# A change to a kernel

A Trainium2 kernel in raw Bass. Each change is traced through the code before it is run; then its result is given, and at the end why.

## The inputs

From the reference program:

~~~python
kernel_name = 'mk_cond_resid_d4_seqx_r4_663d24'
~~~

The reference program's inputs, by name, type and shape:

~~~text
x: float32 [32, 64, 512]
itok_B_0_7: int32 [32]
fside_8xS_0: float32 [8, 64]
itok_B_0_6: int32 [32]
itok_B_1_198: int32 [32]
L0_cond_weights: float32 [8, 64, 64]
L1_cond_Wg: float32 [512, 2048]
L1_cond_Wu: float32 [512, 2048]
L1_cond_Wd: float32 [2048, 512]
L1_cond_Ag: float32 [8, 512, 16]
L1_cond_Bg: float32 [8, 16, 2048]
L1_cond_Au: float32 [8, 512, 16]
L1_cond_Bu: float32 [8, 16, 2048]
L1_cond_Ad: float32 [8, 2048, 16]
L1_cond_Bd: float32 [8, 16, 512]
L2_cond_W: float32 [512, 512]
L2_cond_A: float32 [8, 16, 512]
L2_cond_Bm: float32 [8, 512, 16]
L2_cond_scalings: float32 [8]
L3_cond_weights: float32 [200, 64, 64]
~~~

## The kernel

This version passes the check below. Parts that the changes do not touch are left out, as marked.

~~~python
import concourse.bass as bass
from concourse import mybir
from contextlib import ExitStack
def conditioned_residual_stack(nc, x, idx_a, bias0, idx_b, idx_c, w0, wg, wu, wd, ag, bg, au, bu, ad, bd,
                               w2, a2, b2, scal2, w3, out):
    f32, r32, i32 = mybir.dt.float32, mybir.dt.float32r, mybir.dt.int32
    u32 = mybir.dt.uint32
    ALU = mybir.AluOpType
    ACT = mybir.ActivationFunctionType
    X = mybir.AxisListType.X
    SAMPLES, POS, FEAT = x.shape
    HIDDEN = wg.shape[1]
    ADAPTERS, _, RANK = ag.shape
    P = 128
    PAIRS = SAMPLES // 2
    GP = 4
    GROUPS = PAIRS // GP
    TOK = GP * P
    KT = FEAT // P
    FT = HIDDEN // P
    SLOTS = ADAPTERS * RANK
    T = GROUPS * FT
# ... lines 23 to 27 left out
    ds, ts = bass.ds, bass.ts
    ctx = ExitStack()
    with ctx:
        def sb(name, shape, dt=f32, stack=ctx):
            return stack.enter_context(nc.sbuf_tensor(name, shape, dt))
        def sem(name):
            return ctx.enter_context(nc.semaphore(name))
        bank = [ctx.enter_context(nc.psum_tensor(f"bank{i}", [P, 512], f32)) for i in range(8)]
        X1 = sb("X1", [P, PAIRS, FEAT])
        ident = sb("ident", [P, P])
# ... lines 38 to 47 stand in the diff
        DN = FEAT + SLOTS
        DMAS = 6
        stage = [sb(f"stage{s}", [P, GU + DN], f32, early) for s in range(2)]
        gu = [sb(f"gu{s}", [P, 2, 2, KT + 1, P], r32, early) for s in range(2)]
        s_wload = [sem(f"s_wload{s}") for s in range(2)]
        s_guh, s_gul, s_up = sem("s_guh"), sem("s_gul"), sem("s_up")
        def later(n, least):
            return not isinstance(n, int) or n >= least
        def load_weights(eng, f, s):
            g2 = stage[s][:, 0:GU].rearrange("p (j k f) -> p j k f", j=2, k=KT + 1)
            cols = ds(f * P, P)
            for j, (w, b) in enumerate(((wg, bg_rows), (wu, bu_rows))):
                eng.dma_start(g2[:, j, 0:KT, :], w.rearrange("(k p) f -> p k f", p=P)[:, :, cols]).then_inc(s_wload[s], 16)
                eng.dma_start(g2[:, j, KT, :], b[:, cols]).then_inc(s_wload[s], 16)
            eng.dma_start(stage[s][:, GU:GU + FEAT], wd[cols, :]).then_inc(s_wload[s], 16)
        def load_ad(eng, f, s):
            eng.dma_start(stage[s][:, GU + FEAT:GU + DN], ad_raw[:, ds(f, 1), :]).then_inc(s_wload[s], 16)
        def gu_high(act, t, s, n):
            act.wait_ge(s_wload[s], 16 * DMAS * (n + 1))
            if later(t, 2):
                act.wait_ge(s_up, t - 1)
            nc.scalar.activation(gu[s][:, 0, :, :, :].rearrange("p j k f -> p (j k f)"),
                                 stage[s][:, 0:GU], ACT.Copy).then_inc(s_guh, 1)
        def gu_low(dve, t, s):
            dve.wait_ge(s_guh, t + 1)
# ... lines 73 to 100 stand in the diff
        s_zero, s_tabh, s_tabl = sem("s_zero"), sem("s_tabh"), sem("s_tabl")
        s_xload = [sem(f"s_xload{p}") for p in range(GP)]
        s_xrest = sem("s_xrest")
        s_xkept = [sem(f"s_xkept{s}") for s in range(2)]
        s_w0 = [sem(f"s_w0_{s}") for s in range(2)]
        s_w3 = sem("s_w3")
# ... lines 107 to 113 stand in the diff
                for n, v in enumerate((idx_a, idx_b, idx_c)):
# ... lines 115 to 131 stand in the diff
            def _(pool):
                nc.gpsimd.iota(row_i[:, 0:1], [[0, 1]], base=0, channel_multiplier=1).then_inc(s_consts, 1)
                nc.gpsimd.iota(lane[:, :], [[0, PAIRS]], base=0, channel_multiplier=1).then_inc(s_consts, 1)
                nc.gpsimd.iota(napt[:, :], [[1, ADAPTERS]], base=0, channel_multiplier=0).then_inc(s_consts, 1)
                nc.gpsimd.memset(ident[:, :], 0.0).then_inc(s_pch, 1)
                pool.wait_ge(s_pch, 1)
# ... lines 138 to 155 left out
            def _(act):
                act.dma_start(scal[:, :], scal2.partition_broadcast(P)).then_inc(s_small, 16)
                with nc.allow_non_contiguous_dma(reason="512 values, once"):
                    for s in range(2):
                        act.dma_start(biasT[s * POS:(s + 1) * POS, :], bias0.rearrange("n d -> d n")).then_inc(s_small, 16)
                for j, a in enumerate((ag, au)):
# ... lines 162 to 167 stand in the diff
                    if later(p, 2):
                        act.wait_ge(s_l0, p - 1)
                    nc.scalar.activation(xh[s][:, 0, :], X1[:, ds(p, 1), :].rearrange("p a t -> p (a t)"), ACT.Copy).then_inc(s_xh, 1)
                    act.wait_ge(s_w0[s], 16 * (n + 1))
                    for h in range(2):
# ... lines 173 to 216 stand in the diff
                def link(ins):
                    chain[0] += 1
                    ins.then_inc(s_dch, 1)
                    dve.wait_ge(s_dch, chain[0])
                for s in range(2):
                    nc.vector.memset(w0bd[s][:, :, :].bitcast(f32), 0.0).then_inc(s_zero, 1)
# ... lines 223 to 236 left out
                def bias_and_masks():
# ... lines 238 to 253 left out
                def x_low(p, s):
                    dve.wait_ge(s_xh, p + 1)
                    nc.vector.tensor_tensor(xh[s][:, 1, :], X1[:, ds(p, 1), :].rearrange("p a t -> p (a t)"), xh[s][:, 0, :].bitcast(f32), ALU.subtract)
                    dve.wait_ge(s_w0h, p + 1)
                    for h in range(2):
                        rows = slice(h * POS, (h + 1) * POS)
# ... lines 260 to 466 stand in the diff
                                            ALU.subtract).then_inc(s_wdl, 1)
                def gated(t, s):
                    dve.wait_ge(s_up, t + 1)
                    dve.wait_ge(s_silu, t + 1)
                    nc.vector.tensor_tensor(hid[s][:, :], psUp[:, :], hid[s][:, :], ALU.mult).then_inc(s_hid, 1)
                def hid_low(t, s):
                    dve.wait_ge(s_hh, t + 1)
                    nc.vector.tensor_tensor(hs[s][:, 1, :], hid[s][:, :], hs[s][:, 0, :].bitcast(f32),
                                            ALU.subtract).then_inc(s_hl, 1)
# ... lines 476 to 484 left out
                def x2(g):
                    dve.wait_ge(s_lb, g + 1)
                    for j in range(GP):
                        dst = X1[:, ds(GP * g + j, 1), :].rearrange("p a f -> p (a f)")
                        last = nc.vector.tensor_tensor(dst, psD[j][:, :], dst, ALU.add)
                    last.then_inc(s_x2, 1)
                def step(t, s):
                    gu_low(dve, t, s)
# ... lines 493 to 512 stand in the diff
                def table_low(n):
                    dve.wait_ge(s_th, n + 1)
                    nc.vector.tensor_tensor(tab[n][0][:, 1, :], tab_bank[n][:, :], tab[n][0][:, 0, :].bitcast(f32),
                                            ALU.subtract).then_inc(s_tl, 1)
                for n in range(3):
                    table_low(n)
                ud_mask(GROUPS - 1)
                for n in range(3, TABS):
                    table_low(n)
# ... lines 522 to 543 stand in the diff
                    for j in range(GP):
                        for n, (a, b) in enumerate(((0, 0), (0, 1), (1, 0))):
                            nc.tensor.matmul(psD[j][:, :], hs[s][:, a, j * P:(j + 1) * P], wds[s][:, b, 0:FEAT],
                                             start=(first and n == 0), stop=False)
                    for n, (a, b) in enumerate(((0, 0), (0, 1), (1, 0))):
                        last = nc.tensor.matmul(psUd[:, :], wds[s][:, a, FEAT:DN], hs[s][:, b, :],
                                                start=(first and n == 0), stop=(final and n == 2))
                    last.then_inc(s_down, 1)
                def lora_down(g):
                    pe.wait_ge(s_udl, g + 1)
                    for j in range(GP):
                        for n, (a, b) in enumerate(((0, 0), (0, 1), (1, 0))):
# ... lines 556 to 585 stand in the diff
                        last = nc.tensor.transpose(tab_bank[n][:, k * P:(k + 1) * P], tab[n][1][k], ident[:, :])
                    last.then_inc(s_tt, 1)
                table(0)
                pe.wait_ge(s_silu, T)
                table(1)
                pe.wait_ge(s_tl, 1)
                table(2)
                down(T - 1, 1, final=True)
                pe.wait_ge(s_tl, 3)
# ... lines 595 to 601 stand in the diff
        x2s = [sb(f"x2s{s}", [P, 2, FEAT]) for s in range(2)]
        x2t = [sb(f"x2t{s}", [P, 2, KT, DUO], r32) for s in range(2)]
        u2 = sb("u2", [P, DUO])
        u2s = sb("u2s", [P, 2, DUO], r32)
        x3 = [[sb(f"x3_{s}_{q}", [P, FEAT]) for q in range(2)] for s in range(2)]
# ... lines 607 to 616 left out
        with nc.Block() as block:
            @block.sync
            def _(sp):
                def load(d, s):
                    sp.dma_start(x2s[s][:, :, :], X1[:, ds(2 * d, 2), :]).then_inc(c_x2[s], 16)
# ... lines 622 to 641 left out
            def _(act):
                def xt_high(d, s):
                    for q in range(2):
                        act.wait_ge(c_tr, 2 * d + q + 1)
                        if later(d, 2) and q == 0:
                            act.wait_ge(c_l2, 2 * d - 2)
                        nc.scalar.activation(x2t[s][:, 0, :, q * P:(q + 1) * P],
                                             pT[q][:, :].rearrange("p (k t) -> p k t", k=KT), ACT.Copy).then_inc(c_xh, 1)
                def u_high(d):
                    act.wait_ge(c_um, d + 1)
                    if later(d, 1):
                        act.wait_ge(c_l2, 2 * d)
                    nc.scalar.activation(u2s[:, 0, :], u2[:, :], ACT.Copy).then_inc(c_uh, 1)
                def x3_high(d, s):
                    for q in range(2):
# ... lines 657 to 660 left out
                        for h in range(2):
                            rows = slice(h * POS, (h + 1) * POS)
                            last = nc.scalar.activation(w3bd[q][rows, 0, rows], w3raw[rows, ds(2 * d + q, 1), :], ACT.Copy)
# ... lines 664 to 681 left out
            def _(dve):
                for q in range(2):
                    nc.vector.memset(w3bd[q][:, :, :].bitcast(f32), 0.0).then_inc(c_zero, 1)
                def xt_low(d, s):
                    for q in range(2):
                        dve.wait_ge(c_xh, 2 * d + q + 1)
                        nc.vector.tensor_tensor(x2t[s][:, 1, :, q * P:(q + 1) * P],
                                                pT[q][:, :].rearrange("p (k t) -> p k t", k=KT),
                                                x2t[s][:, 0, :, q * P:(q + 1) * P].bitcast(f32), ALU.subtract).then_inc(c_xl, 1)
                def u_mask(d):
# ... lines 692 to 747 left out
                def transposes(d, s, n):
                    pe.wait_ge(c_x2[s], 16 * (n + 1))
                    for q in range(2):
                        if later(d, 1):
                            pe.wait_ge(c_xl, 2 * d + q - 1)
                        for k in range(KT):
                            last = nc.tensor.transpose(pT[q][:, k * P:(k + 1) * P], x2s[s][:, q, k * P:(k + 1) * P], ident[:, :])
                        last.then_inc(c_tr, 1)
# ... lines 756 to 816 left out
def kernel(**inputs):
# ... lines 818 to 823 left out
    for name in _INS:
        a = _np.ascontiguousarray(inputs[name])
        arrays[f"in_{name}_dram"] = a
        args.append(nc.dram_tensor(f"in_{name}_dram", a.shape, _mybir.dt.from_np(a.dtype), kind="ExternalInput").ap())
    for i, (shape, dtype) in enumerate(_OUTS):
        dt = _mybir.dt.from_np(_np.dtype(dtype))
        args.append(nc.dram_tensor(f"out_{i}_dram", shape, dt, kind="ExternalOutput").ap())
# ... lines 831 to 833 left out
~~~

## The check

Each version is built for the chip and then run in the instruction-level simulator with its race detector on. The run must end, and the outputs must be finite and agree with the reference within bounds. A version can fail by a data race, a semaphore race, a deadlock, NaN or inf, wrong values, a read of memory that it has not written, or a refusal by the build. The simulator fills memory that was never written with NaN and refuses most reads of bytes that still belong to an earlier tile.

## Change 1, to the kernel above

~~~diff
--- before.py
+++ after.py
@@ -38,10 +38,12 @@
         mask1 = sb("mask1", [P, SAMPLES])
         mask2 = sb("mask2", [P, SAMPLES])
         w3raw = sb("w3raw", [P, PAIRS, POS])
-        XT = sb("XT", [P, 2, KT, PAIRS * P], r32)
+        assert GROUPS == 4
+        XT = sb("XT", [P, 2, KT, 2 * TOK], r32)
+        AGU = sb("AGU", [P, 2, 2, KT, SLOTS], r32)
         early = ExitStack()
         ctx.enter_context(early)
-        UT = sb("UT", [P, 2, 2, PAIRS * P], r32, early)
+        UT = sb("UT", [P, 2, 2, 2 * TOK], r32, early)
         ad_raw = sb("ad_raw", [P, FT, SLOTS], f32, early)
         BDS = sb("BDS", [P, 2, FEAT], r32, early)
         GU = 2 * (KT + 1) * P
@@ -73,28 +75,26 @@
             nc.vector.tensor_tensor(gu[s][:, 1, :, :, :].rearrange("p j k f -> p (j k f)"), stage[s][:, 0:GU],
                                     gu[s][:, 0, :, :, :].rearrange("p j k f -> p (j k f)").bitcast(f32),
                                     ALU.subtract).then_inc(s_gul, 1)
-        pa = ExitStack()
-        idx = sb("idx", [P, 3, SAMPLES], i32, pa)
-        idxf = sb("idxf", [P, 3, SAMPLES], f32, pa)
-        row_i = sb("row_i", [P, 2], i32, pa)
-        row_n = sb("row_n", [P, 1], f32, pa)
-        lane = sb("lane", [P, PAIRS], i32, pa)
-        offs = sb("offs", [P, 2, PAIRS], i32, pa)
-        scal = sb("scal", [P, ADAPTERS], f32, pa)
-        srow = sb("srow", [P, 1], f32, pa)
-        biasT = sb("biasT", [P, ADAPTERS], f32, pa)
-        napt = sb("napt", [P, ADAPTERS], i32, pa)
-        naptf = sb("naptf", [P, ADAPTERS], f32, pa)
-        beq = sb("beq", [P, PAIRS, ADAPTERS], f32, pa)
-        bias = sb("bias", [P, PAIRS], f32, pa)
-        agu_raw = sb("agu_raw", [P, 2, KT, SLOTS], f32, pa)
-        AGU = sb("AGU", [P, 2, 2, KT, SLOTS], r32, pa)
-        bd_raw = sb("bd_raw", [P, FEAT], f32, pa)
-        w0raw = sb("w0raw", [P, PAIRS, POS], f32, pa)
-        w0bd = [sb(f"w0bd{s}", [P, 2, P], r32, pa) for s in range(2)]
-        xh = [sb(f"xh{s}", [P, 2, FEAT], r32, pa) for s in range(2)]
-        x1s = [sb(f"x1s{s}", [P, FEAT], f32, pa) for s in range(2)]
-        ut = [sb(f"ut{j}", [P, TOK], f32, pa) for j in range(2)]
+        idx = sb("idx", [P, 3, SAMPLES], i32, early)
+        idxf = sb("idxf", [P, 3, SAMPLES], f32, early)
+        row_i = sb("row_i", [P, 2], i32, early)
+        row_n = sb("row_n", [P, 1], f32, early)
+        lane = sb("lane", [P, PAIRS], i32, early)
+        offs = sb("offs", [P, 2, PAIRS], i32, early)
+        scal = sb("scal", [P, ADAPTERS], f32, early)
+        srow = sb("srow", [P, 1], f32, early)
+        biasT = sb("biasT", [P, ADAPTERS], f32, early)
+        napt = sb("napt", [P, ADAPTERS], i32, early)
+        naptf = sb("naptf", [P, ADAPTERS], f32, early)
+        beq = sb("beq", [P, PAIRS, ADAPTERS], f32, early)
+        bias = sb("bias", [P, PAIRS], f32, early)
+        agu_raw = sb("agu_raw", [P, 2, KT, SLOTS], f32, early)
+        bd_raw = sb("bd_raw", [P, FEAT], f32, early)
+        w0raw = sb("w0raw", [P, PAIRS, POS], f32, early)
+        w0bd = [sb(f"w0bd{s}", [P, 2, P], r32, early) for s in range(2)]
+        xh = [sb(f"xh{s}", [P, 2, FEAT], r32, early) for s in range(2)]
+        x1s = [sb(f"x1s{s}", [P, FEAT], f32, early) for s in range(2)]
+        ut = [sb(f"ut{j}", [P, TOK], f32, early) for j in range(2)]
         s_idx, s_small, s_tab, s_tab2, s_dch, s_pch = (sem(n) for n in
             ("s_idx", "s_small", "s_tab", "s_tab2", "s_dch", "s_pch"))
         s_consts, s_ident, s_offs = sem("s_consts"), sem("s_ident"), sem("s_offs")
@@ -107,7 +107,30 @@
         s_xh, s_w0h, s_xsplit, s_l0, s_x1 = sem("s_xh"), sem("s_w0h"), sem("s_xsplit"), sem("s_l0"), sem("s_x1")
         s_tr, s_xth, s_xtl, s_u, s_um, s_uh, s_ul = (sem(n) for n in
             ("s_tr", "s_xth", "s_xtl", "s_u", "s_um", "s_uh", "s_ul"))
-        psL0, psT, psU = bank[0:2], bank[2:4], bank[4:6]
+        psL0, psT, psU, psA = bank[2:4], bank[4:6], bank[6:8], bank[7]
+        wds = [sb(f"wds{s}", [P, 2, DN], r32, early) for s in range(2)]
+        hid = [sb(f"hid{s}", [P, TOK], f32, early) for s in range(2)]
+        hs = [sb(f"hs{s}", [P, 2, TOK], r32, early) for s in range(2)]
+        udc = sb("udc", [P, TOK], f32, early)
+        uds = sb("uds", [P, 2, TOK], r32, early)
+        psG, psUp, psD, psUd = bank[0], bank[1], bank[2:6], bank[6]
+        s_wdh, s_wdl = sem("s_wdh"), sem("s_wdl")
+        s_gate, s_silu, s_hid, s_hh, s_hl, s_down = (sem(n) for n in
+            ("s_gate", "s_silu", "s_hid", "s_hh", "s_hl", "s_down"))
+        s_tt, s_th, s_tl = sem("s_tt"), sem("s_th"), sem("s_tl")
+        w2_raw = sb("w2_raw", [P, KT, FEAT], f32, early)
+        a2_raw = sb("a2_raw", [P, FEAT], f32, early)
+        b2_raw = sb("b2_raw", [P, KT, SLOTS], f32, early)
+        W2T = XT[:, :, :, 0:FEAT]
+        A2T = AGU[:, :, 0, :, :]
+        B2T = AGU[:, :, 1, :, :].rearrange("p a k f -> p a (k f)")
+        TABS = KT + 2
+        tab = [(W2T[:, :, n, :], [w2_raw[:, k, n * P:(n + 1) * P] for k in range(KT)]) for n in range(KT)]
+        tab.append((A2T.rearrange("p a k f -> p a (k f)"), [a2_raw[:, k * P:(k + 1) * P] for k in range(KT)]))
+        tab.append((B2T, [b2_raw[:, k, :] for k in range(KT)]))
+        tab_bank = [bank[7], bank[0], bank[7], bank[0], bank[1], bank[7]]
+        assert TOK == FEAT
+        s_udm, s_udh, s_udl, s_lb, s_x2 = (sem(n) for n in ("s_udm", "s_udh", "s_udl", "s_lb", "s_x2"))
         with nc.Block() as block:
             @block.sync
             def _(sp):
@@ -115,17 +138,49 @@
                     sp.dma_start(idx[:, n, :], v.partition_broadcast(P)).then_inc(s_idx, 16)
                 for p in range(GP):
                     sp.dma_start(X1[:, p, :], x_pairs[p * P:(p + 1) * P, :]).then_inc(s_xload[p], 16)
+                for s in range(2):
+                    load_weights(sp, s, s)
                 for g in range(1, GROUPS):
                     sp.dma_start(X1[:, g * GP:(g + 1) * GP, :],
                                  x_pairs[g * TOK:(g + 1) * TOK, :].rearrange("(a p) t -> p a t", p=P)).then_inc(s_xrest, 16)
-                for s in range(2):
-                    load_weights(sp, s, s)
                 def keep(p, s):
                     sp.wait_ge(s_x1, p + 1)
                     sp.dma_start(X1[:, ds(p, 1), :], x1s[s][:, :]).then_inc(s_xkept[s], 16)
-                with sp.Fori(0, PAIRS // 2) as i:
+                def load(t, f, s):
+                    sp.wait_ge(s_wdl, t - 1)
+                    sp.wait_ge(s_gul, t - 1)
+                    load_weights(sp, f, s)
+                    load_ad(sp, f, s)
+                def inner(t0, p0=None):
+                    if p0 is None:
+                        with sp.Fori(1, FT // 2) as i:
+                            for s in range(2):
+                                load(t0 + 2 * i + s, 2 * i + s, s)
+                        return
+                    load(t0 + 2, 2, 0)
+                    with sp.Fori(0, GP // 2) as i:
+                        for s in range(2):
+                            load(t0 + 3 + 2 * i + s, 3 + 2 * i + s, 1 - s)
+                            keep(p0 + 2 * i + s, s)
+                    load(t0 + GP + 3, GP + 3, 1)
+                    with sp.Fori(GP // 2 + 2, FT // 2) as i:
+                        for s in range(2):
+                            load(t0 + 2 * i + s, 2 * i + s, s)
+                keep(0, 0)
+                keep(1, 1)
+                sp.wait_ge(s_tab2, 16 * (ADAPTERS + 1))
+                for s in range(2):
+                    load_ad(sp, s, s)
+                keep(2, 0)
+                keep(3, 1)
+                inner(0, GP)
+                with sp.Fori(1, GROUPS - 1) as g:
                     for s in range(2):
-                        keep(2 * i + s, s)
+                        load(FT * g + s, s, s)
+                    inner(FT * g, GP * g + GP)
+                for s in range(2):
+                    load(FT * (GROUPS - 1) + s, s, s)
+                inner(FT * (GROUPS - 1))
                 for s in range(2):
                     sp.wait_ge(s_xkept[s], 16 * PAIRS // 2)
             @block.gpsimd
@@ -162,6 +217,10 @@
                     for k in range(KT):
                         act.dma_start(agu_raw[:, j, k, :].rearrange("p (n r) -> p n r", n=ADAPTERS),
                                       a[:, k * P:(k + 1) * P, :].rearrange("n p r -> p n r")).then_inc(s_tab, 16)
+                for n in range(ADAPTERS):
+                    act.dma_start(ad_raw[:, :, n * RANK:(n + 1) * RANK],
+                                  ad[n].rearrange("(k p) r -> p k r", p=P)).then_inc(s_tab2, 16)
+                act.dma_start(bd_raw[:, :], bd.rearrange("n r f -> (n r) f")).then_inc(s_tab2, 16)
                 def x_high(p, s, n):
                     if not later(p, GP):
                         act.wait_ge(s_xload[p], 16)
@@ -173,44 +232,102 @@
                         last = nc.scalar.activation(w0bd[s][h * POS:(h + 1) * POS, 0, h * POS:(h + 1) * POS],
                                                     w0raw[h * POS:(h + 1) * POS, ds(p, 1), :], ACT.Copy)
                     last.then_inc(s_w0h, 1)
-                def xt_high(p, s):
+                def xt_high(p, col, bank):
                     act.wait_ge(s_tr, p + 1)
-                    nc.scalar.activation(XT[:, 0, :, ds(p * P, P)],
-                                         psT[s][:, :].rearrange("p (k t) -> p k t", k=KT), ACT.Copy).then_inc(s_xth, 1)
-                def u_high(g, j):
+                    nc.scalar.activation(XT[:, 0, :, ds(col, P)],
+                                         bank[:, :].rearrange("p (k t) -> p k t", k=KT), ACT.Copy).then_inc(s_xth, 1)
+                def u_high(g, c, j):
                     act.wait_ge(s_um, 2 * g + j + 1)
-                    nc.scalar.activation(UT[:, j, 0, ds(g * TOK, TOK)], ut[j][:, :], ACT.Copy).then_inc(s_uh, 1)
+                    nc.scalar.activation(UT[:, j, 0, ds(c, TOK)], ut[j][:, :], ACT.Copy).then_inc(s_uh, 1)
+                def wd_high(t, s):
+                    if later(t, 2):
+                        act.wait_ge(s_down, t - 1)
+                    nc.scalar.activation(wds[s][:, 0, :], stage[s][:, GU:GU + DN], ACT.Copy).then_inc(s_wdh, 1)
+                def silu(t, s):
+                    act.wait_ge(s_gate, t + 1)
+                    if later(t, 2):
+                        act.wait_ge(s_hl, t - 1)
+                    nc.scalar.activation(hid[s][:, :], psG[:, :], ACT.Silu).then_inc(s_silu, 1)
+                def hid_high(t, s):
+                    act.wait_ge(s_hid, t + 1)
+                    if later(t, 2):
+                        act.wait_ge(s_down, t - 1)
+                    nc.scalar.activation(hs[s][:, 0, :], hid[s][:, :], ACT.Copy).then_inc(s_hh, 1)
+                def step(t, s, n):
+                    gu_high(act, t, s, n)
+                    wd_high(t - 1, 1 - s)
+                    silu(t - 1, 1 - s)
+                def ud_high(g):
+                    act.wait_ge(s_udm, g + 1)
+                    if later(g, 1):
+                        act.wait_ge(s_lb, g)
+                    nc.scalar.activation(uds[:, 0, :], udc[:, :], ACT.Copy).then_inc(s_udh, 1)
+                def inner(t0, n0, g=None, cn=None):
+                    def plain(i, s):
+                        step(t0 + 2 * i + s, s, n0 + i)
+                        hid_high(t0 + 2 * i + s - 1, 1 - s)
+                    if g is not None:
+                        with act.Fori(1, 1 + GP // 2) as i:
+                            for s in range(2):
+                                p = GP * g + 2 * i + s - 2
+                                x_high(p, s, GP // 2 * g + i - 1)
+                                plain(i, s)
+                                xt_high(p, cn + (2 * i + s - 2) * P, psA)
+                        for s in range(2):
+                            plain(1 + GP // 2, s)
+                            u_high(g, cn, s)
+                    with act.Fori(1 if g is None else 2 + GP // 2, FT // 2) as i:
+                        for s in range(2):
+                            plain(i, s)
                 act.wait_ge(s_zero, 2)
                 x_high(0, 0, 0)
                 x_high(1, 1, 0)
                 act.wait_ge(s_tab, 16 * 2 * KT)
                 nc.scalar.activation(AGU[:, 0, :, :, :], agu_raw[:, :, :, :], ACT.Copy).then_inc(s_tabh, 1)
                 x_high(2, 0, 1)
-                xt_high(0, 0)
+                xt_high(0, 0, psT[0])
+                gu_high(act, 0, 0, 0)
                 x_high(3, 1, 1)
-                xt_high(1, 1)
-                for n in range(ADAPTERS):
-                    act.dma_start(ad_raw[:, :, n * RANK:(n + 1) * RANK],
-                                  ad[n].rearrange("(k p) r -> p k r", p=P)).then_inc(s_tab2, 16)
-                act.dma_start(bd_raw[:, :], bd.rearrange("n r f -> (n r) f")).then_inc(s_tab2, 16)
+                for p in range(1, GP):
+                    xt_high(p, p * P, psT[p % 2])
+                for j in range(2):
+                    u_high(0, 0, j)
+                gu_high(act, 1, 1, 0)
+                act.wait_ge(s_tab2, 16 * (ADAPTERS + 1))
+                nc.scalar.activation(BDS[:, 0, :], bd_raw[:, :], ACT.Copy).then_inc(s_tabh, 1)
                 act.wait_ge(s_xrest, 16 * (GROUPS - 1))
-                with act.Fori(1, GROUPS) as g:
-                    for j in range(GP):
-                        p = GP * g + j
-                        x_high(p, j % 2, (GP // 2) * g + j // 2)
-                        xt_high(p - 2, j % 2)
-                        if j >= 2:
-                            u_high(g - 1, j - 2)
-                act.wait_ge(s_tab2, 16 * (ADAPTERS + 1))
-                for s in range(2):
-                    load_ad(act, s, s)
-                nc.scalar.activation(BDS[:, 0, :], bd_raw[:, :], ACT.Copy).then_inc(s_tabh, 1)
-                xt_high(PAIRS - 2, 0)
-                xt_high(PAIRS - 1, 1)
-                gu_high(act, 0, 0, 0)
-                gu_high(act, 1, 1, 0)
-                u_high(GROUPS - 1, 0)
-                u_high(GROUPS - 1, 1)
+                wd_high(0, 0)
+                silu(0, 0)
+                hid_high(0, 0)
+                inner(0, 0, 1, TOK)
+                for raw, src in ((w2_raw, w2.rearrange("(k p) f -> p k f", p=P)), (a2_raw, a2.rearrange("n r f -> (n r) f"))):
+                    act.dma_start(raw[tuple(slice(None) for _ in raw.shape)], src).then_inc(s_tab, 16)
+                for k in range(KT):
+                    act.dma_start(b2_raw[:, k, :].rearrange("p (n r) -> p n r", n=ADAPTERS),
+                                  b2[:, k * P:(k + 1) * P, :].rearrange("n p r -> p n r")).then_inc(s_tab, 16)
+                def turn(g):
+                    t0, n0 = FT * g, FT // 2 * g
+                    step(t0, 0, n0)
+                    hid_high(t0 - 1, 1)
+                    ud_high(g - 1)
+                    step(t0 + 1, 1, n0)
+                    hid_high(t0, 0)
+                with act.Fori(1, GROUPS - 1) as g:
+                    turn(g)
+                    inner(FT * g, FT // 2 * g, g + 1, (g - 1) * TOK)
+                turn(GROUPS - 1)
+                inner(FT * (GROUPS - 1), FT // 2 * (GROUPS - 1))
+                wd_high(T - 1, 1)
+                silu(T - 1, 1)
+                hid_high(T - 1, 1)
+                def table_high(n):
+                    act.wait_ge(s_tt, n + 1)
+                    nc.scalar.activation(tab[n][0][:, 0, :], tab_bank[n][:, :], ACT.Copy).then_inc(s_th, 1)
+                for n in range(3):
+                    table_high(n)
+                ud_high(GROUPS - 1)
+                for n in range(3, TABS):
+                    table_high(n)
             @block.vector
             def _(dve):
                 chain = [0]
@@ -260,207 +377,29 @@
                         last = nc.vector.tensor_tensor(w0bd[s][rows, 1, rows], w0raw[rows, ds(p, 1), :].rearrange("p a d -> p (a d)"),
                                                        w0bd[s][rows, 0, rows].bitcast(f32), ALU.subtract)
                     last.then_inc(s_xsplit, 1)
-                def x1(p, s, n):
+                def x1(p, s, n, bank):
                     dve.wait_ge(s_l0, p + 1)
                     if later(p, 2):
                         dve.wait_ge(s_tr, p - 1)
                         dve.wait_ge(s_xkept[s], 16 * n)
-                    nc.vector.scalar_tensor_tensor(out=x1s[s][:, :], in0=psL0[s][:, :], scalar=bias[:, ds(p, 1)],
+                    nc.vector.scalar_tensor_tensor(out=x1s[s][:, :], in0=bank[:, :], scalar=bias[:, ds(p, 1)],
                                                    in1=X1[:, ds(p, 1), :].rearrange("p a t -> p (a t)"),
                                                    op0=ALU.add, op1=ALU.add).then_inc(s_x1, 1)
-                def xt_low(p, s):
+                def xt_low(p, col, bank):
                     dve.wait_ge(s_xth, p + 1)
-                    nc.vector.tensor_tensor(XT[:, 1, :, ds(p * P, P)],
-                                            psT[s][:, :].rearrange("p (k t) -> p k t", k=KT),
-                                            XT[:, 0, :, ds(p * P, P)].bitcast(f32), ALU.subtract).then_inc(s_xtl, 1)
-                def u_mask(g, j):
+                    nc.vector.tensor_tensor(XT[:, 1, :, ds(col, P)],
+                                            bank[:, :].rearrange("p (k t) -> p k t", k=KT),
+                                            XT[:, 0, :, ds(col, P)].bitcast(f32), ALU.subtract).then_inc(s_xtl, 1)
+                def u_mask(g, j, bank):
                     dve.wait_ge(s_u, 2 * g + j + 1)
                     nc.vector.tensor_tensor(ut[j][:, :].rearrange("p (b t) -> p b t", t=POS),
-                                            psU[j][:, :].rearrange("p (b t) -> p b t", t=POS),
+                                            bank[:, :].rearrange("p (b t) -> p b t", t=POS),
                                             mask1[:, ds(2 * GP * g, 2 * GP)].unsqueeze(2).to_broadcast([P, 2 * GP, POS]),
                                             ALU.mult).then_inc(s_um, 1)
-                def u_low(g, j):
+                def u_low(g, c, j):
                     dve.wait_ge(s_uh, 2 * g + j + 1)
-                    nc.vector.tensor_tensor(UT[:, j, 1, ds(g * TOK, TOK)], ut[j][:, :],
-                                            UT[:, j, 0, ds(g * TOK, TOK)].bitcast(f32), ALU.subtract).then_inc(s_ul, 1)
-                bias_and_masks()
-                x_low(0, 0)
-                x_low(1, 1)
-                x1(0, 0, 0)
-                dve.wait_ge(s_tabh, 1)
-                nc.vector.tensor_tensor(AGU[:, 1, :, :, :], agu_raw[:, :, :, :], AGU[:, 0, :, :, :].bitcast(f32),
-                                        ALU.subtract).then_inc(s_tabl, 1)
-                x_low(2, 0)
-                x1(1, 1, 0)
-                xt_low(0, 0)
-                x_low(3, 1)
-                x1(2, 0, 1)
-                xt_low(1, 1)
-                with dve.Fori(1, GROUPS) as g:
-                    for j in range(GP):
-                        p = GP * g + j
-                        x_low(p, j % 2)
-                        x1(p - 1, (j + 1) % 2, (GP // 2) * g + (j + 1) // 2 - 1)
-                        xt_low(p - 2, j % 2)
-                        if j >= 2:
-                            u_mask(g - 1, j - 2)
-                            u_low(g - 1, j - 2)
-                x1(PAIRS - 1, 1, PAIRS // 2 - 1)
-                dve.wait_ge(s_tabh, 2)
-                nc.vector.tensor_tensor(BDS[:, 1, :], bd_raw[:, :], BDS[:, 0, :].bitcast(f32), ALU.subtract)
-                xt_low(PAIRS - 2, 0)
-                xt_low(PAIRS - 1, 1)
-                gu_low(dve, 0, 0)
-                gu_low(dve, 1, 1)
-                for j in range(2):
-                    u_mask(GROUPS - 1, j)
-                    u_low(GROUPS - 1, j)
-            @block.tensor
-            def _(pe):
-                def layer0(p, s):
-                    pe.wait_ge(s_xsplit, p + 1)
-                    if later(p, 2):
-                        pe.wait_ge(s_x1, p - 1)
-                    for n, (a, b) in enumerate(((0, 0), (0, 1), (1, 0))):
-                        last = nc.tensor.matmul(psL0[s][:, :], w0bd[s][:, a, :], xh[s][:, b, :], start=(n == 0), stop=(n == 2))
-                    last.then_inc(s_l0, 1)
-                def transposes(p, s):
-                    pe.wait_ge(s_x1, p + 1)
-                    if later(p, 2):
-                        pe.wait_ge(s_xtl, p - 1)
-                    for k in range(KT):
-                        last = nc.tensor.transpose(psT[s][:, k * P:(k + 1) * P], x1s[s][:, k * P:(k + 1) * P], ident[:, :])
-                    last.then_inc(s_tr, 1)
-                def lora_in(g, j):
-                    pe.wait_ge(s_xtl, GP * g + GP)
-                    if later(g, 1):
-                        pe.wait_ge(s_um, 2 * g + j - 1)
-                    for k in range(KT):
-                        for n, (a, b) in enumerate(((0, 0), (0, 1), (1, 0))):
-                            last = nc.tensor.matmul(psU[j][:, :], AGU[:, a, j, k, :], XT[:, b, k, ds(g * TOK, TOK)],
-                                                    start=(k == 0 and n == 0), stop=(k == KT - 1 and n == 2))
-                    last.then_inc(s_u, 1)
-                layer0(0, 0)
-                pe.wait_ge(s_ident, 1)
-                for p in range(1, GP):
-                    layer0(p, p % 2)
-                    transposes(p - 1, (p - 1) % 2)
-                pe.wait_ge(s_tabl, 1)
-                def group(g):
-                    for j in range(GP):
-                        p = GP * g + j
-                        layer0(p, j % 2)
-                        transposes(p - 1, (j + 1) % 2)
-                        if j >= 2:
-                            lora_in(g - 1, j - 2)
-                group(1)
-                with pe.Fori(2, GROUPS) as g:
-                    group(g)
-                transposes(PAIRS - 1, 1)
-                lora_in(GROUPS - 1, 0)
-                lora_in(GROUPS - 1, 1)
-        pa.close()
-        left = ExitStack()
-        wds = [sb(f"wds{s}", [P, 2, DN], r32, left) for s in range(2)]
-        hid = [sb(f"hid{s}", [P, TOK], f32, left) for s in range(2)]
-        hs = [sb(f"hs{s}", [P, 2, TOK], r32, left) for s in range(2)]
-        udc = sb("udc", [P, TOK], f32, left)
-        uds = sb("uds", [P, 2, TOK], r32, left)
-        psG, psUp, psD, psUd = bank[0], bank[1], bank[2:6], bank[6]
-        s_wdh, s_wdl = sem("s_wdh"), sem("s_wdl")
-        s_gate, s_silu, s_hid, s_hh, s_hl, s_down = (sem(n) for n in
-            ("s_gate", "s_silu", "s_hid", "s_hh", "s_hl", "s_down"))
-        s_tt, s_th, s_tl = sem("s_tt"), sem("s_th"), sem("s_tl")
-        w2_raw = sb("w2_raw", [P, KT, FEAT], f32, left)
-        a2_raw = sb("a2_raw", [P, FEAT], f32, left)
-        b2_raw = sb("b2_raw", [P, KT, SLOTS], f32, left)
-        W2T = XT[:, :, :, 0:FEAT]
-        A2T = XT[:, :, 0, TOK:2 * TOK].rearrange("p a (k f) -> p a k f", k=KT)
-        B2T = XT[:, :, 1, TOK:2 * TOK]
-        TABS = KT + 2
-        tab = [(W2T[:, :, n, :], [w2_raw[:, k, n * P:(n + 1) * P] for k in range(KT)]) for n in range(KT)]
-        tab.append((XT[:, :, 0, TOK:2 * TOK], [a2_raw[:, k * P:(k + 1) * P] for k in range(KT)]))
-        tab.append((B2T, [b2_raw[:, k, :] for k in range(KT)]))
-        tab_bank = [bank[7], bank[0], bank[7], bank[0], bank[1], bank[7]]
-        assert 2 * TOK <= (GROUPS - 1) * TOK and TOK == FEAT
-        s_udm, s_udh, s_udl, s_lb, s_x2 = (sem(n) for n in ("s_udm", "s_udh", "s_udl", "s_lb", "s_x2"))
-        with nc.Block() as block:
-            @block.sync
-            def _(sp):
-                def load(f, s):
-                    load_weights(sp, f, s)
-                    load_ad(sp, f, s)
-                with sp.Fori(1, FT // 2) as i:
-                    for s in range(2):
-                        sp.wait_ge(s_wdl, 2 * i + s - 1)
-                        sp.wait_ge(s_gul, 2 * i + s - 1)
-                        load(2 * i + s, s)
-                with sp.Fori(1, GROUPS) as g:
-                    with sp.Fori(0, FT // 2) as i:
-                        for s in range(2):
-                            sp.wait_ge(s_wdl, FT * g + 2 * i + s - 1)
-                            sp.wait_ge(s_gul, FT * g + 2 * i + s - 1)
-                            load(2 * i + s, s)
-            @block.scalar
-            def _(act):
-                for raw, src in ((w2_raw, w2.rearrange("(k p) f -> p k f", p=P)), (a2_raw, a2.rearrange("n r f -> (n r) f"))):
-                    act.dma_start(raw[tuple(slice(None) for _ in raw.shape)], src).then_inc(s_tab, 16)
-                for k in range(KT):
-                    act.dma_start(b2_raw[:, k, :].rearrange("p (n r) -> p n r", n=ADAPTERS),
-                                  b2[:, k * P:(k + 1) * P, :].rearrange("n p r -> p n r")).then_inc(s_tab, 16)
-                def wd_high(t, s):
-                    if later(t, 2):
-                        act.wait_ge(s_down, t - 1)
-                    nc.scalar.activation(wds[s][:, 0, :], stage[s][:, GU:GU + DN], ACT.Copy).then_inc(s_wdh, 1)
-                def silu(t, s):
-                    act.wait_ge(s_gate, t + 1)
-                    if later(t, 2):
-                        act.wait_ge(s_hl, t - 1)
-                    nc.scalar.activation(hid[s][:, :], psG[:, :], ACT.Silu).then_inc(s_silu, 1)
-                def hid_high(t, s):
-                    act.wait_ge(s_hid, t + 1)
-                    if later(t, 2):
-                        act.wait_ge(s_down, t - 1)
-                    nc.scalar.activation(hs[s][:, 0, :], hid[s][:, :], ACT.Copy).then_inc(s_hh, 1)
-                def step(t, s, n):
-                    gu_high(act, t, s, n)
-                    wd_high(t - 1, 1 - s)
-                    silu(t - 1, 1 - s)
-                def ud_high(g):
-                    act.wait_ge(s_udm, g + 1)
-                    if later(g, 1):
-                        act.wait_ge(s_lb, g)
-                    nc.scalar.activation(uds[:, 0, :], udc[:, :], ACT.Copy).then_inc(s_udh, 1)
-                def inner(t0, n0):
-                    with act.Fori(1, FT // 2) as i:
-                        for s in range(2):
-                            step(t0 + 2 * i + s, s, n0 + i)
-                            hid_high(t0 + 2 * i + s - 1, 1 - s)
-                wd_high(0, 0)
-                silu(0, 0)
-                hid_high(0, 0)
-                inner(0, 0)
-                with act.Fori(1, GROUPS) as g:
-                    t0, n0 = FT * g, FT // 2 * g
-                    step(t0, 0, n0)
-                    hid_high(t0 - 1, 1)
-                    ud_high(g - 1)
-                    step(t0 + 1, 1, n0)
-                    hid_high(t0, 0)
-                    inner(t0, n0)
-                wd_high(T - 1, 1)
-                silu(T - 1, 1)
-                hid_high(T - 1, 1)
-                def table_high(n):
-                    act.wait_ge(s_tt, n + 1)
-                    nc.scalar.activation(tab[n][0][:, 0, :], tab_bank[n][:, :], ACT.Copy).then_inc(s_th, 1)
-                for n in range(3):
-                    table_high(n)
-                ud_high(GROUPS - 1)
-                for n in range(3, TABS):
-                    table_high(n)
-            @block.vector
-            def _(dve):
+                    nc.vector.tensor_tensor(UT[:, j, 1, ds(c, TOK)], ut[j][:, :],
+                                            UT[:, j, 0, ds(c, TOK)].bitcast(f32), ALU.subtract).then_inc(s_ul, 1)
                 def wd_low(t, s):
                     dve.wait_ge(s_wdh, t + 1)
                     nc.vector.tensor_tensor(wds[s][:, 1, :], stage[s][:, GU:GU + DN], wds[s][:, 0, :].bitcast(f32),
@@ -493,20 +432,59 @@
                     wd_low(t - 1, 1 - s)
                     gated(t - 1, 1 - s)
                     hid_low(t - 1, 1 - s)
-                def inner(t0):
-                    with dve.Fori(1, FT // 2) as i:
+                def inner(t0, g=None, cn=None):
+                    if g is not None:
+                        with dve.Fori(1, 1 + GP // 2) as i:
+                            for s in range(2):
+                                p = GP * g + 2 * i + s - 2
+                                x_low(p, s)
+                                step(t0 + 2 * i + s, s)
+                                x1(p, s, GP // 2 * g + i - 1, psA)
+                                xt_low(p, cn + (2 * i + s - 2) * P, psA)
+                        for s in range(2):
+                            step(t0 + GP + 2 + s, s)
+                            u_mask(g, s, psA)
+                            u_low(g, cn, s)
+                    with dve.Fori(1 if g is None else 2 + GP // 2, FT // 2) as i:
                         for s in range(2):
                             step(t0 + 2 * i + s, s)
-                wd_low(0, 0)
-                gated(0, 0)
-                hid_low(0, 0)
-                inner(0)
-                with dve.Fori(1, GROUPS) as g:
+                def turn(g):
                     step(FT * g, 0)
                     ud_mask(g - 1)
                     step(FT * g + 1, 1)
                     x2(g - 1)
-                    inner(FT * g)
+                bias_and_masks()
+                x_low(0, 0)
+                x_low(1, 1)
+                x1(0, 0, 0, psL0[0])
+                x1(1, 1, 0, psL0[1])
+                dve.wait_ge(s_tabh, 1)
+                nc.vector.tensor_tensor(AGU[:, 1, :, :, :], agu_raw[:, :, :, :], AGU[:, 0, :, :, :].bitcast(f32),
+                                        ALU.subtract).then_inc(s_tabl, 1)
+                x_low(2, 0)
+                xt_low(0, 0, psT[0])
+                x1(2, 0, 1, psL0[0])
+                x_low(3, 1)
+                xt_low(1, P, psT[1])
+                x1(3, 1, 1, psL0[1])
+                gu_low(dve, 0, 0)
+                for p in range(2, GP):
+                    xt_low(p, p * P, psT[p % 2])
+                for j in range(2):
+                    u_mask(0, j, psU[j])
+                    u_low(0, 0, j)
+                gu_low(dve, 1, 1)
+                dve.wait_ge(s_tabh, 2)
+                nc.vector.tensor_tensor(BDS[:, 1, :], bd_raw[:, :], BDS[:, 0, :].bitcast(f32), ALU.subtract).then_inc(s_tabl, 1)
+                wd_low(0, 0)
+                gated(0, 0)
+                hid_low(0, 0)
+                inner(0, 1, TOK)
+                with dve.Fori(1, GROUPS - 1) as g:
+                    turn(g)
+                    inner(FT * g, g + 1, (g - 1) * TOK)
+                turn(GROUPS - 1)
+                inner(FT * (GROUPS - 1))
                 wd_low(T - 1, 1)
                 gated(T - 1, 1)
                 hid_low(T - 1, 1)
@@ -522,22 +500,48 @@
                 x2(GROUPS - 1)
             @block.tensor
             def _(pe):
-                def half(j, t, s, g, psum, done):
-                    for k in range(KT + 1):
+                def layer0(p, s, bank):
+                    pe.wait_ge(s_xsplit, p + 1)
+                    if bank is psA:
+                        pe.wait_ge(s_xtl, p)
+                    elif p >= 2:
+                        pe.wait_ge(s_x1, p - 1)
+                    for n, (a, b) in enumerate(((0, 0), (0, 1), (1, 0))):
+                        last = nc.tensor.matmul(bank[:, :], w0bd[s][:, a, :], xh[s][:, b, :], start=(n == 0), stop=(n == 2))
+                    last.then_inc(s_l0, 1)
+                def transposes(p, s, bank):
+                    pe.wait_ge(s_x1, p + 1)
+                    if bank is not psA and p >= 2:
+                        pe.wait_ge(s_xtl, p - 1)
+                    for k in range(KT):
+                        last = nc.tensor.transpose(bank[:, k * P:(k + 1) * P], x1s[s][:, k * P:(k + 1) * P], ident[:, :])
+                    last.then_inc(s_tr, 1)
+                def lora_in(g, c, j, bank):
+                    pe.wait_ge(s_xtl, GP * g + GP)
+                    if bank is psA and j == 1:
+                        pe.wait_ge(s_um, 2 * g + j)
+                    for k in range(KT):
                         for n, (a, b) in enumerate(((0, 0), (0, 1), (1, 0))):
-                            src = XT[:, b, k, ds(g * TOK, TOK)] if k < KT else UT[:, j, b, ds(g * TOK, TOK)]
+                            last = nc.tensor.matmul(bank[:, :], AGU[:, a, j, k, :], XT[:, b, k, ds(c, TOK)],
+                                                    start=(k == 0 and n == 0), stop=(k == KT - 1 and n == 2))
+                    last.then_inc(s_u, 1)
+                def half(j, s, c, psum, done, ks=range(KT + 1)):
+                    for k in ks:
+                        for n, (a, b) in enumerate(((0, 0), (0, 1), (1, 0))):
+                            src = XT[:, b, k, ds(c, TOK)] if k < KT else UT[:, j, b, ds(c, TOK)]
                             last = nc.tensor.matmul(psum[:, :], gu[s][:, a, j, k, :], src,
                                                     start=(k == 0 and n == 0), stop=(k == KT and n == 2))
-                    last.then_inc(done, 1)
-                def gate(t, s, g):
+                    if KT in ks:
+                        last.then_inc(done, 1)
+                def gate(t, s, c):
                     pe.wait_ge(s_gul, t + 1)
                     if later(t, 1):
                         pe.wait_ge(s_silu, t)
-                    half(0, t, s, g, psG, s_gate)
-                def up(t, s, g):
+                    half(0, s, c, psG, s_gate)
+                def up(t, s, c):
                     if later(t, 1):
                         pe.wait_ge(s_hid, t)
-                    half(1, t, s, g, psUp, s_up)
+                    half(1, s, c, psUp, s_up)
                 def down(t, s, first=False, final=False):
                     pe.wait_ge(s_hl, t + 1)
                     pe.wait_ge(s_wdl, t + 1)
@@ -556,30 +560,66 @@
                             last = nc.tensor.matmul(psD[j][:, :], uds[:, a, j * P:(j + 1) * P], BDS[:, b, :],
                                                     start=False, stop=(n == 2))
                     last.then_inc(s_lb, 1)
-                def inner(t0, g):
-                    with pe.Fori(1, FT // 2) as i:
+                def inner(t0, c, g=None, cn=None):
+                    def plain(i):
                         for s in range(2):
                             t = t0 + 2 * i + s
-                            gate(t, s, g)
-                            up(t, s, g)
+                            gate(t, s, c)
+                            up(t, s, c)
                             down(t - 1, 1 - s)
-                gate(0, 0, 0)
-                up(0, 0, 0)
+                    if g is not None:
+                        with pe.Fori(1, 1 + GP // 2) as i:
+                            for s in range(2):
+                                t, p = t0 + 2 * i + s, GP * g + 2 * i + s - 2
+                                gate(t, s, c)
+                                layer0(p, s, psA)
+                                up(t, s, c)
+                                transposes(p, s, psA)
+                                down(t - 1, 1 - s)
+                        for s in range(2):
+                            t = t0 + GP + 2 + s
+                            gate(t, s, c)
+                            lora_in(g, cn, s, psA)
+                            up(t, s, c)
+                            down(t - 1, 1 - s)
+                    with pe.Fori(1 if g is None else 2 + GP // 2, FT // 2) as i:
+                        plain(i)
+                def turn(g, c):
+                    t0 = FT * g
+                    pe.wait_ge(s_ul, 2 * g + 2)
+                    gate(t0, 0, c)
+                    down(t0 - 1, 1, final=True)
+                    up(t0, 0, c)
+                    gate(t0 + 1, 1, c)
+                    lora_down(g - 1)
+                    up(t0 + 1, 1, c)
+                    pe.wait_ge(s_x2, g)
+                    down(t0, 0, first=True)
+                layer0(0, 0, psL0[0])
+                pe.wait_ge(s_ident, 1)
+                for p in range(1, GP):
+                    layer0(p, p % 2, psL0[p % 2])
+                    transposes(p - 1, (p - 1) % 2, psT[(p - 1) % 2])
+                transposes(GP - 1, 1, psT[1])
+                pe.wait_ge(s_tabl, 1)
+                for j in range(2):
+                    lora_in(0, 0, j, psU[j])
+                pe.wait_ge(s_gul, 1)
+                half(0, 0, 0, psG, s_gate, range(KT))
+                half(1, 0, 0, psUp, s_up, range(KT))
+                pe.wait_ge(s_ul, 2)
+                half(0, 0, 0, psG, s_gate, [KT])
+                half(1, 0, 0, psUp, s_up, [KT])
                 gate(1, 1, 0)
                 up(1, 1, 0)
                 down(0, 0, first=True)
-                inner(0, 0)
-                with pe.Fori(1, GROUPS) as g:
-                    t0 = FT * g
-                    gate(t0, 0, g)
-                    down(t0 - 1, 1, final=True)
-                    up(t0, 0, g)
-                    gate(t0 + 1, 1, g)
-                    lora_down(g - 1)
-                    up(t0 + 1, 1, g)
-                    pe.wait_ge(s_x2, g)
-                    down(t0, 0, first=True)
-                    inner(t0, g)
+                inner(0, 0, 1, TOK)
+                pe.wait_ge(s_tabl, 2)
+                with pe.Fori(1, GROUPS - 1) as g:
+                    turn(g, 2 * TOK - g * TOK)
+                    inner(FT * g, 2 * TOK - g * TOK, g + 1, (g - 1) * TOK)
+                turn(GROUPS - 1, TOK)
+                inner(FT * (GROUPS - 1), TOK)
                 pe.wait_ge(s_tab, 16 * (2 * KT + 2 + KT))
                 def table(n):
                     for k in range(KT):
@@ -595,7 +635,6 @@
                 for n in range(3, TABS):
                     table(n)
                 lora_down(GROUPS - 1)
-        left.close()
         early.close()
         DUO = 2 * P
         DUOS = PAIRS // 2
~~~

### Trace

**Step 1. Hunks in order.**
- XT and UT shrink to 2·TOK columns. AGU moves to the long-lived stack. GROUPS must be 4.
- The `pa` tensors move to `early`. The second block's `wds`, `hid`, `hs`, `udc`, `uds` and table buffers also join `early`. psL0 is banks 2–3, psT 4–5, psU 6–7 and psA is bank 7. A2T and B2T move into AGU.
- sync: weights load early, and `keep` interleaves with `load`.
- scalar, vector and tensor: the two blocks merge. Groups 1–3 of the first layer run inside the previous group's hidden loop.
- The block boundary between the two phases and `left.close()` are gone. The waits on `s_xkept` now sit at the end of the merged sync queue.

**Step 2. Space.** Does the union still fit? XT loses 32768 bytes and UT 16384, 49152 in all. Added to the former first-phase set: wds 10240, hid 4096, hs 8192, udc 2048, uds 4096, w2_raw 8192, a2_raw 2048, b2_raw 2048, 40960 in all. The first-phase set passed and is now 8192 bytes larger than this one. After `early.close()` XT plus AGU hold 40960 against the earlier 65536. It fits.

**Step 3. Opening, groups' first pairs.** Could `gu_high(act, 0, 0, 0)` stall the start? It waits for `s_wload[0]` at 96, which is five weight DMAs plus `load_ad`. Sync reaches `load_ad` after `keep(1, 1)` (`s_x1` ≥ 2) and `s_tab2`, whose DMAs scalar issues before its first `x_high`. Vector does x1(0) and x1(1) after layer0(0) and layer0(1), neither of which needs `gu_high`. So 96 arrives and x_high(3) follows.
`lora_in(0, 0, 1, psU[1])` has `bank is psA` true, since psU[1] is bank[7]. It waits `s_um` ≥ 1, which u_mask(0,0) gives after the j=0 `s_u`. No cycle.

**Step 4. Banks in the opening.** psG and psUp are banks 0 and 1, used by nothing earlier. `down(0, 0, first=True)` writes banks 2–6. Banks 2–3 were read by x1(0..3); the PE waited `s_x1` ≥ 4 in transposes(3). Banks 4–5 were read through xt_low(3); lora_in waits `s_xtl` ≥ 4. Bank 6 was read by u_mask(0,0), and `pe.wait_ge(s_ul, 2)` comes later than that read. The split `half` calls keep one start matmul per bank, and psG and psUp are different banks, so the cleared bits of one do not touch the other.

**Step 5. psA through a group.** For p=4, t=2, layer0 waits `s_xtl` ≥ 4 and writes bank 7. x1(4) reads it, transposes(4) waits `s_x1` ≥ 5 and rewrites it. xt_high then xt_low read it, and layer0(5) waits `s_xtl` ≥ 5. lora_in(1, ..., 0) waits `s_xtl` ≥ 8; j=1 waits `s_um` ≥ 3. The next layer0(8)'s wait `s_xtl` ≥ 8 does not by itself cover u_mask(1,1). However `turn(1)` has already waited `s_ul` ≥ 4, and u_low(1,1) follows that mask. The same wait, `s_ul` ≥ 8, precedes table(0) in bank 7.

**Step 6. Loop progress.** Sync does load(2), then load(3), keep(4), load(4), keep(5), load(5), keep(6), load(6), keep(7), load(7). gu_high(4) needs load(4), hence `s_x1` ≥ 5, which x1(4) gives in the t=2 trip, and `s_wdl` ≥ 3, given in step(3). x1(6, 0, 3) needs `s_xkept[0]` ≥ 48: keeps 0, 2, 4 are issued. For p=8, n=4 needs keeps 0, 2, 4, 6. Scalar's xt_high(4) waits for transposes(4), which follows up(2), whose `s_hid` ≥ 2 comes from vector's step(2) before x1(4). No circular wait appears.

**Step 7. XT and UT columns.** PE reads c = 0 for group 0, then 2·TOK − g·TOK: 512 for g=1, 0 for g=2, then TOK for g=3. Writers use cn = TOK, then (g−1)·TOK = 0 and 512. Overwriting columns 0 with group 2 waits on transposes(8), issued on the in-order PE after group 0's matmuls. W2T takes columns 0–511 while group 3 uses 512–1023. A2T and B2T replace AGU after lora_in(3), with the same `(k f)` width of 512. These hold.

**Step 8. X1 between `keep` and `x2`.** This is where the removed boundary mattered. The earlier first block ended with sync waiting `sp.wait_ge(s_xkept[s], 16 * PAIRS // 2)`, and x2 ran in a later block. Now both share one block. x2 does `dve.wait_ge(s_lb, g + 1)` and then reads and writes `X1[:, ds(GP * g + j, 1), :]`, the very bytes `keep` writes from x1s.

Which keeps has vector observed? The only printed vector wait is in x1, `dve.wait_ge(s_xkept[s], 16 * n)`.
- x2(0) follows x1(6) and x1(7) with n=3: keeps 0–5 done; it touches 0–3. Covered.
- x2(1) follows n=5 at p=10, 11: keeps 0–9 done; it touches 4–7. Covered.
- x2(2) follows n=7 at p=14, 15: keeps 0–13 done; it touches 8–11. Covered.
- x2(3) has no later x1. Keeps 0–13 done; it touches 12–15. Pairs 14 and 15 would need `s_xkept` = 128 on both slots, and vector last waited 112.

**Step 9. Is another path present?** `s_lb` ≥ 4 comes from PE's lora_down(3), which depends on weights, hid and tables. Sync issues loads after keep(15) on its queue, and scalar waits on their `s_wload`. The Trainium skill's DMA page says completion is not FIFO per issuing engine, so a later load's count does not prove an earlier keep landed. Sync's final wait for 128 signals no engine before the block ends. Lines 476–484 are left out; they lie in the unchanged text before x2, and no printed line there supplies the wait.

So X1[:, 14] and X1[:, 15] are written by DMA and read and rewritten by vector with nothing ordering them. In time the keeps land a whole group earlier, so values would likely come right, yet the detector looks at order.

**Step 10. Weighing.** Space, banks, column halves and progress close. The one open place is x2(GROUPS − 1) against keep(14) and keep(15), independent of timing. Forecast: the race detector is expected to report unordered accesses to X1. What could spare it is a detector that treats one queue's DMAs as ordered, or an unseen wait.

Verdict before the run: it fails with a data race (chance of passing: 22 in 100).

### Result

The version passed the check.

## Why change 1 passed

A near version deadlocked:

~~~text
DeadlockException: Deadlock detected!
simulate(): machine quiescent with 10 timeline(s) still parked — deadlock:
  Core 0: DVE waits for ACT, ACT waits for SP, SP waits for DVE.
  The program has branches, so an instruction said to be still to come may never run.
  Core 0: DVE is stuck at I-1292 (TensorTensor, kernel.py:371): s_xh (Sem127) is 3 and must be >= 4. ACT I-636 (Activation, kernel.py:227) would add 1, but comes 2 instructions after I-633, where ACT is stuck; 4 more instructions would add to it.
[cut]
~~~

From that version to this one:

~~~diff
--- before.py
+++ after.py
@@ -167,9 +167,11 @@
                         for s in range(2):
                             load(t0 + 2 * i + s, 2 * i + s, s)
-                for p in range(GP):
-                    keep(p, p % 2)
+                keep(0, 0)
+                keep(1, 1)
                 sp.wait_ge(s_tab2, 16 * (ADAPTERS + 1))
                 for s in range(2):
                     load_ad(sp, s, s)
+                keep(2, 0)
+                keep(3, 1)
                 inner(0, GP)
                 with sp.Fori(1, GROUPS - 1) as g:
~~~

The easiest place to break is the opening's cross-engine loop. Scalar runs `gu_high(act, 0, 0, 0)` before `x_high(3, 1, 1)`, and that call waits for `s_wload[0]` at 96: five weight DMAs plus the one from `load_ad`. So `load_ad` must not sit behind a keep that needs pair 3.

The passing order puts only `keep(0, 0)` and `keep(1, 1)` first. They need `s_x1` of 1 and 2, which vector gives before `x_low(3, 1)`. `keep(2, 0)` and `keep(3, 1)` come after `load_ad`.

The near version ran all four keeps first. `keep(3, 1)` needs `s_x1` at 4, but `x1(3, 1, 1, psL0[1])` follows `x_low(3, 1)`, which waits `s_xh` at 4. The message shows that wait with `s_xh` at 3, and the ring DVE, ACT, SP. The I-633 where ACT is stuck is likely `gu_high`; the printed part of the message does not name its wait.

The rule comes from the code: on an in-order queue, no wait may precede an issue which that wait itself depends on.

The trace in hindsight. Step 9 went wrong, and step 10's forecast rests on it. Step 8 rightly found that the last `s_xkept` wait is 112, but step 9's "nothing ordering them" is false. Step 9 used the DMA page's "not FIFO per issuing engine" without checking its condition: the page's example is a later DMA on one engine after an earlier one on sixteen.

Here `keep` and the later `wd` load both have 128 as slowest dimension, so each uses 16 engines. The same page says each increment lands only after every earlier write from that engine. After `keep(15)` sync issues more loads; the full `s_wload` count reaches scalar's `gu_high`, then vector through `s_guh`, well before `x2(GROUPS - 1)`. That chain orders the pair by the page. The passing version has this pair and the checker did not report it; no chip run exists.

Step 3 closed the real deadlock risk correctly, and the byte counts of step 2 recount.

To carry over. When two phases merge onto shared in-order queues, check each queue's opening for a wait placed before an issue that its own signaller needs. Before calling a DMA write unordered, check whether a later DMA on the same queue, covering all the same engines, is waited for in full.
